# A change to a kernel

A Trainium2 kernel in raw Bass. Each change is traced through the code before it is run; then its result is given, and at the end why.

## The inputs

The reference program's inputs, by name, type and shape:

~~~text
L0_attn_x: float32 [2, 1024, 1024]
L0_attn_wq_a: float32 [256, 1024]
L0_attn_q_a_ln_w: float32 [256]
L0_attn_wq_b: float32 [4096, 256]
L0_attn_wkv_a: float32 [128, 1024]
L0_attn_kv_a_ln_w: float32 [64]
L0_attn_wkv_b: float32 [6144, 64]
L0_attn_wo: float32 [1024, 4096]
L0_ffn_weight: float32 [1024, 1024]
L0_ffn_bias: float32 [1024]
L0_ffn_lora_A: float32 [3, 16, 1024]
L0_ffn_lora_B: float32 [3, 1024, 16]
L0_ffn_lora_start_indices: int32 [4]
~~~

## The kernel

This version passes the check below. Parts that the changes do not touch are left out, as marked.

~~~python
import itertools
from contextlib import ExitStack
import numpy as np
import concourse.bass as bass
from concourse import mybir
ALU = mybir.AluOpType
ACT = mybir.ActivationFunctionType
AX_X = mybir.AxisListType.X
F32 = mybir.dt.float32
F32R = mybir.dt.float32r
BF16 = mybir.dt.bfloat16
I32 = mybir.dt.int32
P = 128
BANK = 512
B, S, D = 2, 1024, 1024
T = B * S
NT = T // P
DT = D // P
H = 32
PAIRS = H // 2
# ... lines 21 to 40 left out
class Ctx:
    def __init__(self, nc, stack):
        self.nc, self.stack, self.homes = nc, stack, {}
    def sb(self, name, shape, dt=F32):
        tile = self.stack.enter_context(self.nc.sbuf_tensor(name, shape, dt))
        self.homes[name] = self.nc.sbuf_base - 4 * int(np.prod(shape[1:]))
        return tile
    def ps(self, name, shape, dt=F32):
        return self.stack.enter_context(self.nc.psum_tensor(name, shape, dt))
    def sem(self, name):
        return self.stack.enter_context(self.nc.semaphore(name))
def steady(eng, body, steps, lead, lag=0, start=None):
    first = 4
    rounds = (steps - lead) // 2
    for n in range(-lead if start is None else start, first):
        body(n, n % 2, lambda m, n=n: 0 <= n + m < steps)
    with eng.Fori(first // 2, rounds) as r:
# ... lines 58 to 64 left out
def later(n, least):
    return not isinstance(n, int) or n >= least
def constants_phase(nc, k):
    with ExitStack() as stack:
# ... lines 69 to 72 left out
        def _(pool):
            nc.gpsimd.memset(k.ident[:], 0.0).then_inc(cleared, 1)
            nc.gpsimd.memset(k.eps_ln[:], LN_EPS)
            nc.gpsimd.memset(k.eps_rms[:], RMS_EPS)
            pool.wait_ge(cleared, 1)
            nc.gpsimd.affine_select(out=k.ident[:], in_=k.ident[:], compare_op=ALU.not_equal, fill=1.0, base=0,
# ... lines 79 to 98 stand in the diff
        nc.vector.bn_stats(self.st[:, j, 6:12], self.xt[:, j, 512:1024]).then_inc(self.stats, 1)
        dve.wait_ge(self.stats, n + 1)
        dve.sem_inc(self.passed, 1)
        nc.vector.bn_aggr(self.mv[:, j, :], self.st[:, j, :]).then_inc(self.var, 1)
    def root_of(self, nc, act, eps, n, j):
        act.wait_ge(self.var, n + 1)
        nc.scalar.activation(self.std[:, j, :], self.mv[:, j, 1:2], ACT.Sqrt, bias=eps, scale=1.0).then_inc(self.root, 1)
# ... lines 106 to 108 left out
    def normalise(self, nc, dve, n, j):
        self.invert(nc, dve, n, j)
        dve.wait_ge(self.inv, n + 1)
        nc.vector.tensor_scalar(self.xn[:, j, :], self.xt[:, j, :], self.mv[:, j, 0:1], self.rstd[:, j, :],
                                ALU.subtract, ALU.mult).then_inc(self.normed, 1)
    def turn(self, nc, pe, ident, n, j):
        pe.wait_ge(self.normed, n + 1)
        for g in range(2):
            if later(n, 1):
                pe.wait_ge(self.lo, n * 2 + g - 1)
            for q in range(4):
                ins = nc.tensor.transpose(self.ps[:, g, q * P:(q + 1) * P],
                                          self.xn[:, j, (4 * g + q) * P:(4 * g + q + 1) * P], ident[:])
            ins.then_inc(self.turned, 1)
    def split_hi(self, nc, act, n, j, product, per_tile):
        if later(n, 2):
            act.wait_ge(product, (n - 1) * per_tile)
        for g in range(2):
            act.wait_ge(self.turned, n * 2 + g + 1)
            nc.scalar.activation(self.xT[:, j, HI, 4 * g:4 * g + 4, :], self.ps[:, g, :].rearrange("p (a b) -> p a b", a=4),
                                 ACT.Copy).then_inc(self.hi, 1)
    def split_lo(self, nc, dve, n, j):
        for g in range(2):
            dve.wait_ge(self.hi, n * 2 + g + 1)
            nc.vector.tensor_tensor(self.xT[:, j, LO, 4 * g:4 * g + 4, :].rearrange("p a b -> p (a b)"), self.ps[:, g, :],
                                    self.xT[:, j, HI, 4 * g:4 * g + 4, :].rearrange("p a b -> p (a b)").bitcast(F32),
                                    ALU.subtract).then_inc(self.lo, 1)
def loads_of(n, j):
    return (n - j) * 8 + 16
SLOTS = 4
PIECES = B * DT
AHEAD = DT + 2
def ffn_steps(eng, step):
    def has(n):
        return lambda m: n + m < NT
    step(1, 1, 0, range(DT, AHEAD), has(1))
    for n in range(2, NT // 2):
        step(n, n % 2, 0, range(n + DT, n + DT + 1), has(n))
    with eng.Fori(NT // 4, NT // 2 - 2) as r:
        for j in range(2):
# ... lines 149 to 162 stand in the diff
            lora_a = c.sb("lora_a", [GATED, D])
            lora_b = c.sb("lora_b", [GATED, D])
            gated = c.sb("gated", [GATED, B, D])
            starts = c.sb("starts", [GATED, STARTS], I32)
            startf = c.sb("startf", [GATED, STARTS])
            hit = c.sb("hit", [GATED, B, STARTS])
            count = c.sb("count", [GATED, B])
            wanted = c.sb("wanted", [GATED, 1])
            chosen = c.sb("chosen", [GATED, B])
# ... lines 172 to 178 stand in the diff
        with_bias, product, result = c.sem(tag + "with_bias"), c.sem(tag + "product"), c.sem(tag + "result")
        stored = [c.sem(tag + f"stored{j}") for j in range(2)]
        block = stack.enter_context(nc.Block())
        def piece_ready(eng, i):
            if w_d is None:
# ... lines 184 to 189 stand in the diff
                                 ALU.subtract).then_inc(w_lo[i % 2], 1)
        @block.sync
        def _(sp):
            def load_x(m, jm):
                sp.dma_start(f.xt[:, jm, :], src_d[bass.ds(m * P, P), :]).then_inc(f.x_in[jm], 16)
            def load_w(i):
                src = sum_d[i * P:(i + 1) * P, :] if w_d is None else w_d[:, (i % DT) * D:(i % DT + 1) * D]
                sp.dma_start(w_in[:, i % SLOTS, :], src).then_inc(w_loaded[i % SLOTS], 16)
            def renew(i):
                if w_d is not None:
                    sp.wait_ge(summed, i + 1)
                    sp.dma_start(sum_d[i * P:(i + 1) * P, :], w_in[:, i % SLOTS, :]).then_inc(w_stored[i % SLOTS], 16)
                i = i - 1
                if 0 <= i < PIECES - SLOTS:
                    sp.wait_ge(w_lo[i % 2], i // 2 + 1)
# ... lines 205 to 221 stand in the diff
                    sp.wait_ge(f.normed, i)
                    sp.wait_ge(with_bias, i)
                    load_x(i + 1, (i + 1) % 2)
            def step(n, j, b, pieces, has):
                if not later(n, 2):
                    sp.wait_ge(result, 2)
                    sp.dma_start(dst_d[0:P, :], xo[:, 0, :]).then_inc(stored[0], 16)
                if has(3):
                    sp.wait_ge(f.normed, n + 2)
                    sp.wait_ge(with_bias, n + 2)
                    load_x(n + 3, (j + 1) % 2)
# ... lines 233 to 235 left out
                sp.dma_start(dst_d[bass.ds(n * P, P), :], xo[:, j, :]).then_inc(stored[j], 16)
            ffn_steps(sp, step)
            for j in range(2):
                sp.wait_ge(stored[j], 16 * NT // 2)
            if w_d is not None:
                for j in range(SLOTS):
                    sp.wait_ge(w_stored[j], 16 * PIECES // SLOTS)
        @block.gpsimd
        def _(pool):
            def add_bias(n, j):
                pool.wait_ge(f.x_in[j], loads_of(n, j))
                if later(n, 2):
                    pool.wait_ge(stored[j], (n - j) * 8)
                nc.gpsimd.tensor_tensor(xo[:, j, :], f.xt[:, j, :], bias_half[:], ALU.add).then_inc(with_bias, 1)
# ... lines 250 to 252 left out
                        pool.wait_ge(w_hi, i + 1)
                        low(nc.gpsimd, i)
            if w_d is not None:
                for a in range(ADAPTERS):
# ... lines 257 to 262 stand in the diff
            pieces_low(range(4, DT))
            def step(n, j, b, pieces, has):
                pieces_low(pieces)
                if has(1):
                    add_bias(n + 1, (j + 1) % 2)
            ffn_steps(pool, step)
        @block.scalar
# ... lines 270 to 280 stand in the diff
                pieces_hi([i])
                if i in (4, 5):
                    f.root_of(nc, act, k.eps_ln[:], i - 2, i % 2)
            def step(n, j, b, pieces, has):
                if has(1):
                    f.split_hi(nc, act, n + 1, (j + 1) % 2, product, 2)
                pieces_hi(pieces)
                if has(2) and later(n, 2):
                    f.root_of(nc, act, k.eps_ln[:], n + 2, j)
            ffn_steps(act, step)
        @block.tensor
        def _(pe):
            def outer_products(i):
                if w_d is None:
# ... lines 295 to 299 left out
                if i % DT == 0:
                    pe.wait_ge(gate, i // DT + 1)
                for half in range(2):
                    ins = nc.tensor.matmul(ps_w[:, half, :], gated[:, i // DT, (i % DT) * P:(i % DT + 1) * P],
                                           lora_b[:, half * BANK:(half + 1) * BANK], start=True, stop=True)
# ... lines 305 to 309 left out
            for i in range(DT):
                if i + 2 <= DT:
                    outer_products(i + 2)
                pe.wait_ge(w_hi, i + 1)
                pe.wait_ge(w_lo[i % 2], i // 2 + 1)
                for tile in range(2):
                    pe.wait_ge(f.lo, tile * 2 + 2)
                    for half in range(2):
                        for n, (a, m) in enumerate(PASSES):
                            ins = nc.tensor.matmul(psy[:, tile, half, :], f.xT[:, tile, a, i, :],
                                                   weff[:, 0, m, i, half * BANK:(half + 1) * BANK],
                                                   start=(i == 0 and n == 0), stop=(i == DT - 1 and n == 2))
                        if i == DT - 1:
                            ins.then_inc(product, 1)
            def step(n, j, b, pieces, has):
                if has(1):
                    f.turn(nc, pe, k.ident, n + 1, (j + 1) % 2)
                for i in pieces:
                    if i > DT:
                        outer_products(i)
                if later(n, 2):
                    pe.wait_ge(f.lo, n * 2 + 2)
                    pe.wait_ge(result, n * 2 - 2)
                    if b == 1:
                        pe.wait_ge(w_lo[0], PIECES // 2)
                        pe.wait_ge(w_lo[1], PIECES // 2)
                    for half in range(2):
                        for i, (a, m) in enumerate(PASSES):
                            for dt in range(DT):
                                ins = nc.tensor.matmul(psy[:, j, half, :], f.xT[:, j, a, dt, :],
                                                       weff[:, b, m, dt, half * BANK:(half + 1) * BANK],
                                                       start=(i == 0 and dt == 0), stop=(i == 2 and dt == DT - 1))
                        ins.then_inc(product, 1)
            ffn_steps(pe, step)
        @block.vector
        def _(dve):
            def make_pieces(pieces):
                for i in pieces:
                    if w_d is not None:
                        dve.wait_ge(w_loaded[i % SLOTS], 16 * (i // SLOTS + 1))
                        dve.wait_ge(outer, i + 1)
                        nc.vector.tensor_tensor(w_in[:, i % SLOTS, :], ps_w[:].rearrange("p a n -> p (a n)"),
                                                w_in[:, i % SLOTS, :], ALU.add).then_inc(summed, 1)
# ... lines 353 to 370 left out
            def results(n, j):
                dve.wait_ge(with_bias, n + 1)
                for half in range(2):
                    dve.wait_ge(product, n * 2 + half + 1)
                    w = slice(half * BANK, (half + 1) * BANK)
                    nc.vector.scalar_tensor_tensor(out=xo[:, j, w], in0=psy[:, j, half, :], scalar=0.5,
# ... lines 377 to 390 stand in the diff
                gate_of(1)
            dve.wait_ge(bias_in, 16)
            nc.vector.tensor_scalar(bias_half[:], bias_half[:], 0.5, None, ALU.mult).then_inc(halved, 1)
            for i in range(2, DT):
                make_pieces([i])
                if i in (3, 4):
                    f.stats_of(nc, dve, i - 1, (i - 1) % 2, loads_of(i - 1, (i - 1) % 2))
                if i in (5, 6):
                    dve.wait_ge(f.turned, 2 * (i - 4))
                    f.normalise(nc, dve, i - 3, (i - 3) % 2)
            def step(n, j, b, pieces, has):
                if not later(n, 2):
# ... lines 403 to 406 left out
                if has(2) and later(n, 2):
                    f.stats_of(nc, dve, n + 2, j, loads_of(n + 2, j))
                    dve.wait_ge(f.turned, n * 2 + 2)
# ... lines 410 to 415 stand in the diff
        self.wpe = c.sb("wpe", [P, 2, QRT, ROPE])
        self.wq = c.sb("wq", [P, 2, 2, QRT, QHD], F32R)
        self.q = c.sb("q", [P, 2, 2, S], F32R)
        self.f_done, self.f_hi, self.f_split = c.sem("f_done"), c.sem("f_hi"), c.sem("f_split")
        self.q_done, self.q_copied = c.sem("q_done"), c.sem("q_copied")
        self.rope_parts, self.roped = c.sem("rope_parts"), c.sem("roped")
        self.q_hi, self.q_lo = c.sem("q_hi"), c.sem("q_lo")
# ... lines 423 to 442 left out
    def copy(self, nc, act, bank, qf, swapped, number):
        act.wait_ge(self.q_done, number + 1)
        if later(number, 2):
# ... lines 446 to 464 left out
def latents_phase(nc, k, src_d, args, ahead, v_d):
    wa_d, lnw_d, cos_d, sin_d = args
    wa_v = wa_d.rearrange("p (a n) -> p a n", a=DT)
    tag = "l_"
    with ExitStack() as stack:
        c = Ctx(nc, stack)
        f = Front(c, tag)
        wa_in = c.sb("wa_in", [P, DT, LAT])
        wa = c.sb("wa", [P, 2, DT, LAT], F32R)
        lnw = c.sb("lnw", [P, QR + KVR])
        cos = c.sb("l_cos", [P, NT, ROPE])
        sin = c.sb("l_sin", [P, NT, ROPE])
# ... lines 477 to 484 left out
        psl = c.ps("psl", [P, 2, BANK])
        ps2 = c.ps("ps2", [P, 2, BANK])
        psq = c.ps("psq", [P, 2, BANK])
# ... lines 488 to 493 left out
        w_loaded = [c.sem(f"l_w_loaded{g}") for g in range(4)]
        w_hi, w_lo = c.sem("l_w_hi"), c.sem("l_w_lo")
        small_in, scaled = c.sem("l_small_in"), c.sem("l_scaled")
        mask_cleared, mask_made = c.sem("mask_cleared"), c.sem("mask_made")
        product, rooted, inverted = c.sem("l_product"), c.sem("l_rooted"), c.sem("l_inverted")
# ... lines 499 to 503 left out
        def _(sp):
            for m in range(2):
                sp.dma_start(f.xt[:, m, :], src_d[m * P:(m + 1) * P, :]).then_inc(f.x_in[m], 16)
                for g in (2 * m, 2 * m + 1):
                    sp.dma_start(wa_in[:, 2 * g:2 * g + 2, :], wa_v[:, 2 * g:2 * g + 2, :]).then_inc(w_loaded[g], 16)
# ... lines 509 to 511 left out
            def step(n, j, has):
                if has(2):
                    sp.wait_ge(f.normed, n + 1)
                    sp.dma_start(f.xt[:, j, :], src_d[bass.ds((n + 2) * P, P), :]).then_inc(f.x_in[j], 16)
# ... lines 516 to 525 left out
            steady(sp, step, NT, 2, 2, start=0)
            for j in range(2):
                sp.wait_ge(k.v_stored[j], 8 * NT)
        @block.gpsimd
        def _(pool):
            for g in range(4):
                pool.wait_ge(w_hi, g + 1)
                nc.gpsimd.tensor_tensor(wa[:, LO, 2 * g:2 * g + 2, :], wa_in[:, 2 * g:2 * g + 2, :],
                                        wa[:, HI, 2 * g:2 * g + 2, :].bitcast(F32), ALU.subtract).then_inc(w_lo, 1)
# ... lines 535 to 549 left out
        def _(act):
            def weights_hi(g):
                act.wait_ge(w_loaded[g], 16)
                nc.scalar.activation(wa[:, HI, 2 * g:2 * g + 2, :], wa_in[:, 2 * g:2 * g + 2, :], ACT.Copy).then_inc(w_hi, 1)
            def step(n, j, has):
                if not later(n, -1):
# ... lines 556 to 558 left out
                if has(0):
                    act.wait_ge(product, n + 1)
                    if later(n, 2):
# ... lines 562 to 568 left out
                    nc.scalar.activation(rms[:, j, 0:1], ss[:, j, 0:1], ACT.Sqrt, bias=k.eps_rms[:], scale=1.0 / QR)
                    nc.scalar.activation(rms[:, j, 1:2], ss[:, j, 1:2], ACT.Sqrt, bias=k.eps_rms[:], scale=1.0 / KVR).then_inc(rooted, 1)
                if has(3):
                    f.root_of(nc, act, k.eps_ln[:], n + 3, jm)
                if has(2):
                    f.split_hi(nc, act, n + 2, j, product, 1)
# ... lines 575 to 579 left out
                if has(3):
                    if later(n, -1):
                        act.wait_ge(f.turned, n * 2 + 4)
                    act.wait_ge(shifted, n + 4)
                    nc.scalar.activation(f.xn[:, jm, :], f.xt[:, jm, :], ACT.Identity, bias=shift[:, jm, :],
# ... lines 585 to 595 left out
            unrolled(step, NT, 3, 1)
        @block.tensor
        def _(pe):
            def step(n, j, has):
                if has(1):
                    f.turn(nc, pe, k.ident, n + 1, (j + 1) % 2)
                if has(0):
                    if not later(n, 1):
                        pe.wait_ge(w_hi, 4)
                    pe.wait_ge(f.lo, n * 2 + 2)
                    if later(n, 2):
                        pe.wait_ge(latent, n - 1)
                    for i, (a, m) in enumerate(PASSES):
                        if m == LO and not later(n, 1):
                            pe.wait_ge(w_lo, 4)
                        for dt in range(DT):
                            ins = nc.tensor.matmul(psl[:, j, 0:LAT], f.xT[:, j, a, dt, :], wa[:, m, dt, :],
                                                   start=(i == 0 and dt == 0), stop=(i == 2 and dt == DT - 1))
                    ins.then_inc(product, 1)
                if has(-1):
                    jm = (j + 1) % 2
                    pe.wait_ge(latent, n)
                    if later(n, 3):
# ... lines 619 to 634 left out
            unrolled(step, NT, 2, 1)
        @block.vector
        def _(dve):
            def step(n, j, has):
                jm = (j + 1) % 2
                if has(3):
                    f.stats_of(nc, dve, n + 3, jm, loads_of(n + 3, jm))
                if not later(n, 1) and n == 0:
# ... lines 643 to 645 left out
                if has(0):
# ... lines 647 to 650 left out
                    if later(n, 2):
                        dve.wait_ge(turned2, n - 1)
                        dve.wait_ge(k.v_stored[j], loads_of(n - 2, j))
# ... lines 654 to 665 left out
                if has(3):
                    if later(n, -1):
# ... lines 668 to 680 left out
                if not later(n, folded_in + 2) and n == folded_in + 1:
                    for e in range(2):
                        queries.split_fold_lo(nc, dve, psq[:, e, :], e, e + 1)
            steady(dve, step, NT, 3, 1)
# ... lines 685 to 702 left out
class Round:
    def __init__(self, it, first=False, last=False):
        self.it, self.first, self.last = it, first, last
# ... lines 706 to 726 left out
                latest[bank] = job, n, s
def rounds(eng, body):
    body(Round(0, first=True))
    with eng.Fori(1, PAIRS - 1) as it:
# ... lines 731 to 737 stand in the diff
        spots = [("keyT", 0), ("keyT", split), ("q", 0), ("q", split)] + [("prob", split * i) for i in range(4)]
        spots += [("pT", split * i) for i in (0, 1, 2, 3, 6, 7, 4, 5)]
        self.w_in = [at(f"o_w_in{j}", "qnT", row * j, [P, D]) for j in range(SLOTS)]
        self.w = [at(f"o_w{i}", home, skip, [P, 2, D], F32R) for i, (home, skip) in enumerate(spots)]
        self.o_in = at("o_in", "wo", 0, [P, PAIRS, P])
        self.o = [at("o_o0", "qnT", row * SLOTS, [P, 2, PAIRS, P], F32R), at("o_o1", "val", 0, [P, 2, PAIRS, P], F32R)]
        self.x_in = [at("o_x_in0", "cosT", 0, [P, D]), at("o_x_in1", "sinT", 0, [P, D])]
        self.y = [at("o_y0", "mask", 0, [P, D]), at("o_y1", "wq", 0, [P, D])]
        self.ps = psS
        self.src_d, self.dst_d, self.wvo_d = src_d, dst_d, wvo_d
        self.oT_v = oT_d.rearrange("(a p) t -> p a t", p=P)
        self.w_loaded = [c.sem(f"o_w_loaded{j}") for j in range(SLOTS)]
        self.w_hi, self.w_lo = c.sem("o_w_hi"), c.sem("o_w_lo")
        self.o_loaded = [c.sem(f"o_loaded{h}") for h in range(2)]
# ... lines 752 to 758 stand in the diff
        for pair in pairs:
            if pair >= SLOTS:
                sp.wait_ge(self.w_lo, pair - SLOTS + 1)
            sp.dma_start(self.w_in[pair % SLOTS][:], self.wvo_d[pair * P:(pair + 1) * P, :]).then_inc(self.w_loaded[pair % SLOTS], 16)
    def load_outputs(self, sp, n):
# ... lines 764 to 769 stand in the diff
                self.load_outputs(sp, n + 1)
            if has(0):
# ... lines 772 to 784 stand in the diff
    def weights_hi(self, nc, act, pairs):
        for pair in pairs:
            if pair in (0, 1, 8, 9):
                self.outputs_hi(nc, act, pair // 8, pair // 8, pair % 2)
            act.wait_ge(self.w_loaded[pair % SLOTS], 16 * (pair // SLOTS + 1))
            nc.scalar.activation(self.w[pair][:, HI, :], self.w_in[pair % SLOTS][:], ACT.Copy).then_inc(self.w_hi, 1)
    def scalar_steps(self, nc, act):
        def step(n, j, has):
            if has(1) and later(n, 1):
                jm = (j + 1) % 2
# ... lines 795 to 800 stand in the diff
        nc.vector.tensor_tensor(self.o[j][:, LO, self.half_of(h), :], self.o_in[:, self.half_of(h), :],
                                self.o[j][:, HI, self.half_of(h), :].bitcast(F32), ALU.subtract).then_inc(self.o_lo, 1)
    def weights_lo(self, nc, dve, pairs):
        for pair in pairs:
# ... lines 805 to 807 left out
            nc.vector.tensor_tensor(self.w[pair][:, LO, :], self.w_in[pair % SLOTS][:], self.w[pair][:, HI, :].bitcast(F32),
                                    ALU.subtract).then_inc(self.w_lo, 1)
    def vector_steps(self, nc, dve):
        def step(n, j, has):
            if has(1) and later(n, 1):
# ... lines 813 to 818 stand in the diff
                    dve.wait_ge(self.y_stored[j], (n - j) * 8)
                for half in range(2):
                    x = slice(half * BANK, (half + 1) * BANK)
                    dve.wait_ge(self.product, n * 2 + half + 1)
                    nc.vector.tensor_tensor(self.y[j][:, x], self.ps[:, j, x], self.x_in[j][:, x], ALU.add).then_inc(self.result, 1)
        output_steps(dve, step)
    def tensor_steps(self, nc, pe):
        behind = 8
        for p in range(PAIRS + behind):
            for tile, pair in ((0, p), (1, p - behind)):
                if not 0 <= pair < PAIRS:
                    continue
                pe.wait_ge(self.o_lo, 2 * tile + 2 * pair // PAIRS + 1)
                pe.wait_ge(self.w_lo, pair + 1)
                for half in range(2):
                    x = slice(half * BANK, (half + 1) * BANK)
                    for i, (a, m) in enumerate(PASSES):
                        ins = nc.tensor.matmul(self.ps[:, tile, x], self.o[tile][:, a, pair, :], self.w[pair][:, m, x],
                                               start=(pair == 0 and i == 0), stop=(pair == PAIRS - 1 and i == 2))
                    if pair == PAIRS - 1:
                        ins.then_inc(self.product, 1)
        def step(n, j, has):
            if has(0) and later(n, 2):
                pe.wait_ge(self.o_lo, n * 2 + 2)
                pe.wait_ge(self.result, n * 2 - 2)
                for half in range(2):
                    x = slice(half * BANK, (half + 1) * BANK)
                    for pair in range(PAIRS):
                        for i, (a, m) in enumerate(PASSES):
                            ins = nc.tensor.matmul(self.ps[:, j, x], self.o[j][:, a, pair, :], self.w[pair][:, m, x],
                                                   start=(pair == 0 and i == 0), stop=(pair == PAIRS - 1 and i == 2))
                    ins.then_inc(self.product, 1)
        output_steps(pe, step)
def attention_phase(nc, k, args, oT_d, rinv_d, wvo_d, v_d, src_d, dst_d):
    wn_d, wpe_d, wv_d, wo_d = args
    with ExitStack() as stack:
# ... lines 855 to 859 left out
        wo = c.sb("wo", [P, 2, D])
        wvo = c.sb("wvo", [P, BANK])
# ... lines 862 to 868 left out
        psS = c.ps("psS", [P, 2, 2 * BANK])
        psV = c.ps("psV", [P, 4, BANK])
        wo_in, v_in = c.sem("wo_in"), [c.sem(f"v_in{b}") for b in range(B)]
        scored, maxed, allowed, exped, turned = c.sem("scored"), c.sem("maxed"), c.sem("allowed"), c.sem("exped"), c.sem("p_turned")
        zeroed, recip, r_turned = c.sem("zeroed"), c.sem("recip"), c.sem("r_turned")
        r_stored, r_loaded = c.sem("r_stored"), [c.sem(f"r_loaded{ch}") for ch in range(2)]
# ... lines 875 to 881 stand in the diff
            return pT[:, e, t0:t1, CHUNK:S]
        qf, swapped = spare(0, 0, 2), spare(0, 2, 4)
        o_raw, o_scale = spare(1, 0, 2), spare(1, 2, 4)
        def place(n):
            t, size = n // 2, (n // 2 + 1) * P
            if t < 4:
                return psS[:, n % 4 // 2, n % 2 * BANK:n % 2 * BANK + size]
            x = P if t == 4 else 0
            return psS[:, n % 2, x:x + size]
# ... lines 891 to 898 left out
        def upper(bank):
            return (cosT, sinT)[bank // 2][0:KVR, bank % 2 * BANK:(bank % 2 + 1) * BANK]
# ... lines 901 to 903 left out
        def _(sp):
# ... lines 905 to 911 left out
            for j in range(2):
                sp.wait_ge(k.v_stored[j], 8 * NT)
# ... lines 914 to 918 left out
            def turn_scales(it, ch, s):
# ... lines 920 to 922 left out
                for g in range(BLOCKS):
                    if g == BLOCKS - 1 and later(step, 1):
# ... lines 925 to 931 left out
            def store_o(it, ch, s):
                b, pair = s % 2, it + s // 2
                sp.wait_ge(scaled, (it * 2 + s) * 2 + ch + 1)
                sp.dma_start(oT_d[bass.ds(pair * P, P), b * S + ch * CHUNK:b * S + (ch + 1) * CHUNK], o_raw[:, ch, :]).then_inc(o_stored[ch], 16)
            def store_w(it, s):
                half, pair = s % 2, it + s // 2
                sp.wait_ge(w_copied, it * 2 + s + 1)
                sp.dma_start(wvo_d[bass.ds(pair * P, P), half * BANK:(half + 1) * BANK],
                             wvo[:]).then_inc(w_stored, 16)
            def body(r):
                for job, n, s in r.jobs(SP_STEP):
# ... lines 943 to 954 left out
                    if r.last and s == 0 and (job, n) == ("X", 1):
                        sp.wait_ge(q_done, 4 * units)
                        sp.wait_ge(w_stored, 16 * (units - 2))
                        output.load_weights(sp, range(SLOTS))
                    if r.last and s == 0 and (job, n) == ("Y", 1):
                        sp.wait_ge(w_done, units)
                        sp.wait_ge(o_stored[0], 16 * (units - 1))
                        output.load_outputs(sp, 0)
                    if r.last and s == 1 and job == "Z":
                        sp.wait_ge(output.o_lo, 2)
                        output.load_outputs(sp, 1)
                        output.load_weights(sp, range(SLOTS, 2 * SLOTS))
            rounds(sp, body)
            sp.wait_ge(w_stored, 16 * units)
            output.load_weights(sp, range(2 * SLOTS, PAIRS))
            for ch in range(2):
                sp.wait_ge(o_stored[ch], 16 * units)
            output.sync_steps(sp)
        @block.tensor
        def _(pe):
            def vacated(it, users):
                for bank, job, n, s in users:
                    if job == "V":
                        pe.wait_ge(evicted, (it * 2 + s) * 4 + bank + 1)
                    elif job == "Q":
                        pe.wait_ge(q_copied, (it * 2 + s) * 4 + n + 1)
                    elif job == "W":
                        pe.wait_ge(w_copied, it * 2 + s + 1)
                    else:
                        pe.wait_ge(f_split, folds(it, n, s))
# ... lines 985 to 988 left out
            def scores(it, n, s):
                step, t, e, b = it * 2 + s, n // 2, n % 2, s % 2
                if later(step * TILES + emptied(n), 1):
# ... lines 992 to 995 left out
                cut = BANK - P if t == 4 else BANK
                slot, start = (n % 4 // 2, n % 2 * BANK) if t < 4 else (n % 2, P if t == 4 else 0)
                pieces = [(0, min(width, cut))] + ([(cut, width)] if width > cut else [])
                for x0, x1 in pieces:
                    x1 = max(x1, x0 + 2 * P)
                    for i, (a, m) in enumerate(PASSES):
                        ins = nc.tensor.matmul(psS[:, slot, start + x0:start + x1], q[:, e, a, t * P:(t + 1) * P],
                                               k.keyT[:, m, b * S + x0:b * S + x1], start=(i == 0), stop=(i == 2))
                ins.then_inc(scored, 1)
            def values(it, kt, s):
                step, b = it * 2 + s, s % 2
                if kt == 0:
                    pe.wait_ge(turned, step * TILES + TILES)
                    if not later(step, 2):
# ... lines 1010 to 1019 left out
            def fold_output(it, s):
# ... lines 1021 to 1023 left out
                for e in range(2):
                    ins = nc.tensor.matmul(psV[e * KVR:(e + 1) * KVR, 2, :], wv[:, e, :], wo[:, e, half * BANK:(half + 1) * BANK],
                                           start=True, stop=True)
                ins.then_inc(w_done, 1)
            def body(r):
                for (job, n, s), users in r.bank_users(PE_STEP):
                    vacated(r.it, users)
# ... lines 1031 to 1046 left out
        def _(act):
            def copy_queries(it, n, s):
                queries.copy(nc, act, psV[:, n, :], qf[:, n % 2, :], swapped[:, n % 2, :], (it * 2 + s) * 4 + n)
            def query_hi(it, n, s):
                step, row = it * 2 + s, (4 * (n // 2) + 3) * 2 + n % 2
                act.wait_ge(queries.roped, step * 4 + n + 1)
                if later(step, 1):
                    act.wait_ge(scored, (step - 1) * TILES + row + 1)
                queries.high(nc, qf[:, n % 2, :], n)
            def exponentials(it, n, s):
                step, width = it * 2 + s, (n // 2 + 1) * P
                act.wait_ge(maxed, step * TILES + n + 1)
                if n % 8 == 0 and later(step, 2):
                    act.wait_ge(recip, step * 2 - 3 + n // 8)
                row = prob[:, n % RING, 0:width]
                nc.scalar.activation(row, row, ACT.Exp, bias=negmax[:, n % 8:n % 8 + 1], scale=-1.0,
                                     accum_out=rowsum[:, column(n, s):column(n, s) + 1]).then_inc(exped, 1)
            def copy_output_weights(it, s):
                act.wait_ge(w_done, it * 2 + s + 1)
                if later(it * 2 + s, 1):
                    act.wait_ge(w_stored, it * 32 + s * 16)
                nc.scalar.activation(wvo[:], psV[:, 2, :], ACT.Copy).then_inc(w_copied, 1)
            def evict_values(it, bank, s):
                step = it * 2 + s
                act.wait_ge(valued, step * QT + QT)
                if later(step, 1):
                    act.wait_ge(evicted, step * 4 + bank - 3)
                nc.scalar.activation(upper(bank), psV[KVR:P, bank, :], ACT.Copy).then_inc(copied, 1)
            def body(r):
                for job, n, s in r.jobs(ACT_STEP):
# ... lines 1077 to 1084 left out
                    elif job == "O":
                        if r.last and s == 1 and n == 0:
                            act.wait_ge(scored, TILES * units)
                            output.weights_hi(nc, act, range(SLOTS))
                            act.wait_ge(turned, TILES * units)
                            output.weights_hi(nc, act, range(SLOTS, 2 * SLOTS))
# ... lines 1091 to 1094 left out
            output.weights_hi(nc, act, range(2 * SLOTS, 14))
            for ch in range(2):
                act.wait_ge(o_stored[ch], 16 * units)
            output.weights_hi(nc, act, range(14, PAIRS))
            output.scalar_steps(nc, act)
        @block.vector
        def _(dve):
            def maxima(it, n, s):
                li, width = (it * 2 + s) * TILES + n, (n // 2 + 1) * P
                dve.wait_ge(scored, li + 1)
                if later(li, RING):
                    dve.wait_ge(turned, li - RING + 1)
                dve.sem_inc(allowed, 1)
                nc.vector.tensor_tensor_reduce(out=prob[:, n % RING, 0:width], in0=place(n), in1=k.mask[:, S - width:S],
                                               scale=-1.0, scalar=LARGEST, op0=ALU.add, op1=ALU.min,
                                               accum_out=negmax[:, n % 8:n % 8 + 1]).then_inc(maxed, 1)
            def transposes(it, n, s):
                step, t, width = it * 2 + s, n // 2, (n // 2 + 1) * P
                dve.wait_ge(exped, step * TILES + n + 1)
                if later(step, 1):
                    dve.wait_ge(valued, (step - 1) * QT + t + 1)
                nc.vector.transpose(pT[:, n % 2, t, 0:width], prob[:, n % RING, 0:width]).then_inc(turned, 1)
            def row_scales(it, ch, s):
# ... lines 1118 to 1120 left out
                if later(number, 1):
# ... lines 1122 to 1124 left out
                if later(number, 4):
                    dve.wait_ge(r_stored, number * 64 - 192)
                nc.vector.transpose(rinvT[:, x // QT, :], rinv[:]).then_inc(r_turned, 1)
            def join_values(it, bank, s):
                step = it * 2 + s
                dve.wait_ge(copied, step * 4 + bank + 1)
                if later(step, 1):
# ... lines 1132 to 1140 left out
            def body(r):
                for job, n, s in r.jobs(DVE_STEP):
# ... lines 1143 to 1148 left out
                    elif job == "O":
                        if r.last and s == 1 and n == 0:
                            output.weights_lo(nc, dve, range(2 * SLOTS))
# ... lines 1152 to 1155 left out
            output.weights_lo(nc, dve, range(2 * SLOTS, PAIRS))
            output.vector_steps(nc, dve)
# ... lines 1158 to 1188 left out
def output_steps(eng, step):
    steady(eng, step, NT, 1, 1, start=0)
def macaron_block(nc, x, wa, lnw, wn, wpe, wv, wo, cos, sin, cosT, sinT, w, bias, lora_a, lora_b, starts, out):
    x1_d = nc.dram_tensor("x1", (T, D), F32).ap()
    x2_d = nc.dram_tensor("x2", (T, D), F32).ap()
    oT_d = nc.dram_tensor("oT", (PAIRS * P, T), F32).ap()
    rinv_d = nc.dram_tensor("row_scales", (2 * PAIRS, 2 * S), F32).ap()
    v_d = nc.dram_tensor("values", (T, KVR), F32).ap()
    wvo_d = nc.dram_tensor("wvo_fold", (PAIRS * P, D), F32).ap()
    sum_d = nc.dram_tensor("w_sum", (PIECES * P, D), F32).ap()
    with ExitStack() as stack:
        c = Ctx(nc, stack)
        k = Shared()
        k.ident = c.sb("ident", [P, P])
        k.eps_ln = c.sb("eps_ln", [P, 1])
# ... lines 1204 to 1209 stand in the diff
            k.keyT = ci.sb("keyT", [P, 2, T], F32R)
            k.queries, k.homes = Queries(ci), ci.homes
            k.cosT, k.sinT = ci.sb("cosT", [P, S]), ci.sb("sinT", [P, S])
            k.mask = ci.sb("mask", [P, S])
# ... lines 1214 to 1220 stand in the diff
    import math
    dim, base, factor, beta_fast, beta_slow, orig_max = ROPE, 10000.0, 128.0, 32.0, 1.0, 2048
    def corr_dim(r):
        return dim * math.log(orig_max / (r * 2 * math.pi)) / (2 * math.log(base))
# ... lines 1225 to 1236 left out
def kernel(**inputs):
# ... lines 1238 to 1242 left out
    wq_b = get("L0_attn_wq_b").reshape(PAIRS, 2, QHD, QR)
    wkv_b = get("L0_attn_wkv_b").reshape(PAIRS, 2, NOPE + VD, KVR)
# ... lines 1245 to 1248 left out
    blank_rows = _np.zeros((ADAPTERS, 32 - RANK, D), _np.float32)
    data = {
        "x": get("L0_attn_x").reshape(T, D),
        "wa": _np.concatenate([get("L0_attn_wq_a"), wkv_a[:KVR], wkv_a[KVR:][halves]], 0).T.reshape(DT, P, LAT).transpose(1, 0, 2).reshape(P, DT * LAT),
        "lnw": _np.concatenate([get("L0_attn_q_a_ln_w"), get("L0_attn_kv_a_ln_w")]),
        "wn": _np.concatenate([wq_b[:, :, :NOPE], wkv_b[:, :, :NOPE]], 3).transpose(0, 2, 1, 3).reshape(PAIRS, NOPE, 2 * (QR + KVR)),
        "wpe": wq_b[:, :, NOPE:][:, :, halves].reshape(PAIRS, 2, ROPE, QRT, P).transpose(0, 4, 1, 3, 2).reshape(PAIRS, P, 2 * QRT * ROPE),
        "wv": wkv_b[:, :, NOPE:].transpose(0, 2, 1, 3).reshape(PAIRS, VD, 2 * KVR),
        "wo": get("L0_attn_wo").T.reshape(PAIRS, 2, VD, D).transpose(0, 2, 1, 3).reshape(PAIRS, VD, 2 * D),
# ... lines 1258 to 1260 left out
        "w": get("L0_ffn_weight").T.reshape(DT, P, D).transpose(1, 0, 2).reshape(P, DT * D),
        "bias": get("L0_ffn_bias"),
        "lora_a": _np.concatenate([get("L0_ffn_lora_A"), blank_rows], 1).reshape(GATED, D),
        "lora_b": _np.concatenate([get("L0_ffn_lora_B").transpose(0, 2, 1), blank_rows], 1).reshape(GATED, D),
# ... lines 1265 to 1272 left out
    args.append(nc.dram_tensor("out_0", (T, D), F32, kind="ExternalOutput").ap())
    macaron_block(nc, *args)
    r = _run(nc, [arrays], core_ids=[0])
    return r.results[0]["out_0"].reshape(B, S, D)
~~~

## The check

Each version is built for the chip and then run in the instruction-level simulator with its race detector on. The run must end, and the outputs must be finite and agree with the reference within bounds. A version can fail by a data race, a semaphore race, a deadlock, NaN or inf, wrong values, a read of memory that it has not written, or a refusal by the build. The simulator fills memory that was never written with NaN and refuses most reads of bytes that still belong to an earlier tile.

## Change 1, to the kernel above

~~~diff
--- before.py
+++ after.py
@@ -79,20 +79,26 @@
                                     pattern=[[-1, P]], channel_multiplier=1).then_inc(made, 1)
             pool.wait_ge(made, 1)
 class Front:
-    def __init__(self, c, tag):
-        self.xt = c.sb(tag + "xt", [P, 2, D])
-        self.xn = c.sb(tag + "xn", [P, 2, D])
-        self.xT = c.sb(tag + "xT", [P, 2, 2, DT, P], F32R)
+    def __init__(self, c, tag, overlaid=False):
+        if not overlaid:
+            self.xt = c.sb(tag + "xt", [P, 2, D])
+            self.xn = c.sb(tag + "xn", [P, 2, D])
+            self.turns_into(c, tag)
         self.st = c.sb(tag + "st", [P, 2, 12])
         self.mv = c.sb(tag + "mv", [P, 2, 2])
         self.std = c.sb(tag + "std", [P, 2, 1])
         self.rstd = c.sb(tag + "rstd", [P, 2, 1])
-        self.ps = c.ps(tag + "ps_xT", [P, 2, BANK])
         self.x_in = [c.sem(tag + f"x_in{j}") for j in range(2)]
         self.stats, self.var, self.root = c.sem(tag + "stats"), c.sem(tag + "var"), c.sem(tag + "root")
         self.passed = c.sem(tag + "passed")
         self.inv, self.normed = c.sem(tag + "inv"), c.sem(tag + "normed")
         self.turned, self.hi, self.lo = c.sem(tag + "turned"), c.sem(tag + "hi"), c.sem(tag + "lo")
+    def place(self, nc, tag, offset):
+        self.xt = nc.alloc_sbuf_tensor_at(tag + "xt", [P, 2, D], F32, offset=offset)
+        self.xn = nc.alloc_sbuf_tensor_at(tag + "xn", [P, 2, D], F32, offset=offset + 8 * D)
+    def turns_into(self, c, tag):
+        self.xT = c.sb(tag + "xT", [P, 2, 2, DT, P], F32R)
+        self.ps = c.ps(tag + "ps_xT", [P, 2, BANK])
     def stats_of(self, nc, dve, n, j, loads):
         dve.wait_ge(self.x_in[j], loads)
         nc.vector.bn_stats(self.st[:, j, 0:6], self.xt[:, j, 0:512])
@@ -149,14 +155,21 @@
             step(r * 2 + j, j, 1, (), lambda m: True)
     for n in range(NT - 4, NT):
         step(n, n % 2, 1, (), has(n))
-def ffn_phase(nc, tag, k, src_d, dst_d, bias_d, sum_d, w_d=None, adapters=None):
+def ffn_phase(nc, tag, k, src_d, dst_d, bias_d, sum_d, w_d=None, adapters=None, early=None):
     with ExitStack() as stack:
         c = Ctx(nc, stack)
+        if early is None:
+            w_in = c.sb(tag + "w_in", [P, SLOTS, D])
+            f = Front(c, tag)
+            w_loaded = [c.sem(tag + f"w_loaded{j}") for j in range(SLOTS)]
+        else:
+            c.sb(tag + "early", [P, SLOTS + 4, D])
+            assert c.homes[tag + "early"] == early.home
+            w_in, f, w_loaded = early.w_in, early.front, early.w_loaded
+            f.turns_into(c, tag)
+        xo = c.sb(tag + "xo", [P, 2, D])
+        bias_half = c.sb(tag + "bias_half", [P, D])
         weff = c.sb(tag + "weff", [P, B, 2, DT, D], F32R)
-        bias_half = c.sb(tag + "bias_half", [P, D])
-        w_in = c.sb(tag + "w_in", [P, SLOTS, D])
-        f = Front(c, tag)
-        xo = c.sb(tag + "xo", [P, 2, D])
         psy = c.ps(tag + "psy", [P, 2, 2, BANK])
         if w_d is not None:
             ps_w = c.ps(tag + "ps_w", [P, 2, BANK])
@@ -172,7 +185,6 @@
             starts_in, a_in, b_in = c.sem("starts_in"), c.sem("lora_a_in"), c.sem("lora_b_in")
             numbered, chain, gate = c.sem("numbered"), c.sem("chain"), c.sem("gate")
         bias_in, halved = c.sem(tag + "bias_in"), c.sem(tag + "halved")
-        w_loaded = [c.sem(tag + f"w_loaded{j}") for j in range(SLOTS)]
         w_stored = [c.sem(tag + f"w_stored{j}") for j in range(SLOTS)]
         outer, summed, w_hi = c.sem(tag + "outer"), c.sem(tag + "summed"), c.sem(tag + "w_hi")
         w_lo = [c.sem(tag + f"w_lo{j}") for j in range(2)]
@@ -184,6 +196,10 @@
                 eng.wait_ge(w_loaded[i % SLOTS], 16 * (i // SLOTS + 1))
             else:
                 eng.wait_ge(summed, i + 1)
+        def vacated(eng):
+            if early is not None:
+                for j in range(2):
+                    eng.wait_ge(early.x_stored[j], 16 * NT // 2)
         def low(engine, i):
             b, dt = i // DT, i % DT
             engine.tensor_tensor(weff[:, b, LO, dt, :], w_in[:, i % SLOTS, :], weff[:, b, HI, dt, :].bitcast(F32),
@@ -205,17 +221,21 @@
                     if w_d is not None:
                         sp.wait_ge(w_stored[i % SLOTS], 16 * (i // SLOTS + 1))
                     load_w(i + SLOTS)
-            load_x(0, 0)
+            if early is None:
+                load_x(0, 0)
             if w_d is not None:
                 a_d, b_d, starts_d = adapters
                 sp.dma_start(starts[:], starts_d.rearrange("(a n) -> a n", a=1).to_broadcast([GATED, STARTS])).then_inc(starts_in, 16)
                 sp.dma_start(lora_a[:], a_d[:, :]).then_inc(a_in, 16)
                 sp.dma_start(lora_b[:], b_d[:, :]).then_inc(b_in, 16)
-            load_w(0)
-            load_x(1, 1)
+            if early is None:
+                load_w(0)
+                load_x(1, 1)
+            vacated(sp)
             sp.dma_start(bias_half[:], bias_d.rearrange("(a n) -> a n", a=1).to_broadcast([P, D])).then_inc(bias_in, 16)
-            for i in range(1, SLOTS):
-                load_w(i)
+            if early is None:
+                for i in range(1, SLOTS):
+                    load_w(i)
             for i in range(DT):
                 renew(i)
                 if i in (1, 2):
@@ -257,6 +277,7 @@
                     nc.gpsimd.memset(wanted[32 * a:32 * a + 32, :], float(a + 2)).then_inc(numbered, 1)
             pieces_low([0])
             pool.wait_ge(halved, 1)
+            vacated(pool)
             add_bias(0, 0)
             pieces_low([2])
             add_bias(1, 1)
@@ -270,11 +291,15 @@
         def _(act):
             def pieces_hi(pieces):
                 for i in pieces:
+                    if early is not None and i == 1:
+                        vacated(act)
                     piece_ready(act, i)
                     nc.scalar.activation(weff[:, i // DT, HI, i % DT, :], w_in[:, i % SLOTS, :], ACT.Copy).then_inc(w_hi, 1)
-            f.root_of(nc, act, k.eps_ln[:], 0, 0)
+            if early is None:
+                f.root_of(nc, act, k.eps_ln[:], 0, 0)
             pieces_hi([0])
-            f.root_of(nc, act, k.eps_ln[:], 1, 1)
+            if early is None:
+                f.root_of(nc, act, k.eps_ln[:], 1, 1)
             for n in range(2):
                 f.split_hi(nc, act, n, n, product, 2)
             for i in range(1, DT):
@@ -377,14 +402,17 @@
                                                          in1=xo[:, j, w], op0=ALU.mult, op1=ALU.add).then_inc(result, 1)
             if w_d is not None:
                 choose()
-            f.stats_of(nc, dve, 0, 0, loads_of(0, 0))
-            f.normalise(nc, dve, 0, 0)
+            if early is None:
+                f.stats_of(nc, dve, 0, 0, loads_of(0, 0))
+                f.normalise(nc, dve, 0, 0)
             if w_d is not None:
                 gate_of(0)
             make_pieces([0])
-            f.stats_of(nc, dve, 1, 1, loads_of(1, 1))
+            if early is None:
+                f.stats_of(nc, dve, 1, 1, loads_of(1, 1))
             f.split_lo(nc, dve, 0, 0)
-            f.normalise(nc, dve, 1, 1)
+            if early is None:
+                f.normalise(nc, dve, 1, 1)
             make_pieces([1])
             f.split_lo(nc, dve, 1, 1)
             if w_d is not None:
@@ -410,6 +438,22 @@
                     f.normalise(nc, dve, n + 2, j)
                 results(n, j)
             ffn_steps(dve, step)
+class Early:
+    def __init__(self, c, sum_d):
+        self.sum_d = sum_d
+        self.front = Front(c, "f2_", overlaid=True)
+        self.home = -(-c.nc.sbuf_base // 32) * 32
+        self.w_in = c.nc.alloc_sbuf_tensor_at("f2_w_in", [P, SLOTS, D], F32, offset=self.home)
+        self.front.place(c.nc, "f2_", self.home + 4 * D * SLOTS)
+        self.w_loaded = [c.sem(f"f2_w_loaded{j}") for j in range(SLOTS)]
+        self.x_stored = [c.sem(f"o_y_stored{j}") for j in range(2)]
+    def load_weights(self, sp):
+        for i in range(SLOTS):
+            sp.dma_start(self.w_in[:, i, :], self.sum_d[i * P:(i + 1) * P, :]).then_inc(self.w_loaded[i], 16)
+    def load_tokens(self, sp, src_d):
+        for n in range(2):
+            sp.wait_ge(self.x_stored[n], 16)
+            sp.dma_start(self.front.xt[:, n, :], src_d[n * P:(n + 1) * P, :]).then_inc(self.front.x_in[n], 16)
 class Queries:
     def __init__(self, c):
         self.wn = c.sb("wn", [64, 2, QR + KVR])
@@ -731,7 +775,7 @@
         body(Round(it))
     body(Round(PAIRS - 1, last=True))
 class Output:
-    def __init__(self, nc, c, homes, psS, src_d, dst_d, oT_d, wvo_d):
+    def __init__(self, nc, c, homes, psS, src_d, dst_d, oT_d, wvo_d, early, eps):
         def at(name, home, skip, shape, dt=F32):
             return nc.alloc_sbuf_tensor_at(name, shape, dt, offset=homes[home] + skip)
         row, split = 4 * D, 8 * D
@@ -752,7 +796,8 @@
         self.o_hi, self.o_lo = c.sem("o_hi"), c.sem("o_lo")
         self.x_loaded = [c.sem(f"o_x_loaded{j}") for j in range(2)]
         self.product, self.result = c.sem("o_product"), c.sem("o_result")
-        self.y_stored = [c.sem(f"o_y_stored{j}") for j in range(2)]
+        self.y_stored = early.x_stored
+        self.early, self.eps = early, eps
     def half_of(self, h):
         return slice(h * PAIRS // 2, (h + 1) * PAIRS // 2)
     def load_weights(self, sp, pairs):
@@ -764,6 +809,8 @@
         for h in range(2):
             sp.dma_start(self.o_in[:, self.half_of(h), :], self.oT_v[:, self.half_of(h), bass.ds(n * P, P)]).then_inc(self.o_loaded[h], 16)
     def sync_steps(self, sp):
+        sp.wait_ge(self.w_lo, PAIRS)
+        self.early.load_weights(sp)
         def step(n, j, has):
             if has(1) and later(n, 1):
                 sp.wait_ge(self.o_lo, n * 2 + 2)
@@ -772,13 +819,14 @@
                 if later(n, 2):
                     sp.wait_ge(self.result, n * 2 - 2)
                 sp.dma_start(self.x_in[j][:], self.src_d[bass.ds(n * P, P), :]).then_inc(self.x_loaded[j], 16)
+                if not later(n, NT) and n == NT - 1:
+                    sp.wait_ge(self.product, 2 * NT - 2)
+                    self.early.load_tokens(sp, self.dst_d)
             if has(-1):
                 sp.wait_ge(self.result, n * 2)
                 jm = (j + 1) % 2
                 sp.dma_start(self.dst_d[bass.ds((n - 1) * P, P), :], self.y[jm][:]).then_inc(self.y_stored[jm], 16)
         output_steps(sp, step)
-        for j in range(2):
-            sp.wait_ge(self.y_stored[j], 16 * NT // 2)
     def outputs_hi(self, nc, act, n, j, h):
         act.wait_ge(self.o_loaded[h], n * 16 + 16)
         nc.scalar.activation(self.o[j][:, HI, self.half_of(h), :], self.o_in[:, self.half_of(h), :], ACT.Copy).then_inc(self.o_hi, 1)
@@ -795,6 +843,9 @@
                 act.wait_ge(self.product, n * 2)
                 for h in range(2):
                     self.outputs_hi(nc, act, n + 1, jm, h)
+            if not later(n, NT) and n == NT - 1:
+                for m in range(2):
+                    self.early.front.root_of(nc, act, self.eps[:], m, m)
         output_steps(act, step)
     def outputs_lo(self, nc, dve, n, j, h):
         dve.wait_ge(self.o_hi, n * 2 + h + 1)
@@ -813,6 +864,10 @@
                 jm = (j + 1) % 2
                 for h in range(2):
                     self.outputs_lo(nc, dve, n + 1, jm, h)
+            if not later(n, NT) and n == NT - 1:
+                for m in range(2):
+                    self.early.front.stats_of(nc, dve, m, m, loads_of(m, m))
+                    self.early.front.normalise(nc, dve, m, m)
             if has(0):
                 dve.wait_ge(self.x_loaded[j], loads_of(n, j))
                 if later(n, 2):
@@ -875,7 +930,7 @@
         valued, copied, evicted, scaled = c.sem("valued"), c.sem("copied"), c.sem("evicted"), c.sem("scaled")
         o_stored = [c.sem(f"o_stored{ch}") for ch in range(2)]
         w_done, w_copied, w_stored = c.sem("w_done"), c.sem("w_copied"), c.sem("w_stored")
-        output = Output(nc, c, {**k.homes, **c.homes}, psS, src_d, dst_d, oT_d, wvo_d)
+        output = Output(nc, c, {**k.homes, **c.homes}, psS, src_d, dst_d, oT_d, wvo_d, k.early, k.eps_ln)
         units = 2 * PAIRS
         block = stack.enter_context(nc.Block())
         def spare(e, t0, t1):
@@ -1204,6 +1259,7 @@
         k.eps_rms = c.sb("eps_rms", [P, 1])
         constants_phase(nc, k)
         ffn_phase(nc, "f1_", k, x, x1_d, bias, sum_d, w, (lora_a, lora_b, starts))
+        k.early = Early(c, sum_d)
         with ExitStack() as inner:
             ci = Ctx(nc, inner)
             k.qnT = ci.sb("qnT", [P, 2, QRT, T], F32R)
@@ -1214,7 +1270,7 @@
             k.wn_in, k.tab_in, k.v_stored = ci.sem("wn_in"), ci.sem("tab_in"), [ci.sem(f"v_stored{j}") for j in range(2)]
             latents_phase(nc, k, x1_d, (wa, lnw, cos, sin), (wn, wpe, cosT, sinT), v_d)
             attention_phase(nc, k, (wn, wpe, wv, wo), oT_d, rinv_d, wvo_d, v_d, x1_d, x2_d)
-        ffn_phase(nc, "f2_", k, x2_d, out, bias, sum_d)
+        ffn_phase(nc, "f2_", k, x2_d, out, bias, sum_d, early=k.early)
 class Shared:
     pass
 def rope_tables():
~~~

### Trace

1. Hunks in order.
 - `Front`: `overlaid` leaves out xt, xn, xT and the PSUM tile; `place` sets xt and xn at an offset, and `turns_into` makes xT and ps.
 - `ffn_phase`: `early` argument; SBUF order becomes w_in, Front (or a 32 KiB `early` tile), xo, bias_half, weff. w_loaded comes from `early`, and `vacated` waits on `x_stored`.
 - `ffn_phase` engines: SP skips load_x(0), load_x(1) and load_w(0..3). Pool and ACT gain `vacated`. ACT skips two roots; DVE skips two stats/normalise pairs.
 - `Early`: w_in, xt and xn at `home`, its own semaphores, two loaders.
 - `Output`: y_stored becomes `early.x_stored`, SP loads ahead, ACT and DVE gain early steps at n = 15, and the final y_stored wait goes.
 - `macaron_block`: creates `Early` between f1 and the inner phases and passes it on.

2. Which bytes does `Early` share? `self.home = -(-c.nc.sbuf_base // 32) * 32` is taken after f1 is released. The next tile made is `k.qnT`, at that base. f2_w_in takes home+0 to 16 KiB, xt 16 to 24 KiB, xn 24 to 32 KiB. `Output.w_in` is at qnT + 4096·j, so 0 to 16 KiB. `o_o0` is at `row * SLOTS` = 16 KiB with 2·16·128·4 = 16 KiB. The overlay is therefore exactly w_in on w_in, xt on o[0] HI and xn on o[0] LO (taking HI as index 0). In f2 the `early` tile is 8·4 KiB, and the assertion compares its home with the saved one; the inner stack has ended by then. The builder's handling of `alloc_sbuf_tensor_at` is unseen; `Output` already uses it to overlay tiles.

3. Can the early weight load hit weights still in use? `sp.wait_ge(self.w_lo, PAIRS)` needs 16 increments, each on a DVE subtract that reads w_in and w[pair] HI. HI is made by the ACT copy of the same slot, so both readers of all four slots have finished. The source sum_d was stored in f1, whose SP waits `w_stored[j], 16 * PIECES // SLOTS` before ending. Closed.

4. Does that wait block the pipeline? All 16 pairs are loaded before `output.sync_steps(sp)`. DVE makes lo 8..15 before `vector_steps`, from ACT's hi. The outputs_hi calls for pairs 8 and 9 need tile 1, loaded at job Z. None of these needs an x_in load or a store that comes later on SP. No cycle.

5. Is o[0] free when tokens load? `output_steps` runs `steady` with steps 16, lead 1: n = 0..3 plain, then r from 2 up to rounds = 15//2 = 7, so n = 4..13, leaving n = 14, 15 and the trailing 16 as integers (the tail is left out, but the lag argument is 1). `not later(n, NT) and n == NT - 1` is false for a register and true only at 15. There SP waits product ≥ 30. Each tile adds two, PE matmuls complete in program order, and 30 is tiles 0..14. The last even tile is 14, so the last reader of o[0] has finished. The last writer is earlier still: its o_lo was awaited by PE. At n = 15 `has(1)` is false, so nothing rewrites it.

6. Can SP hang at product ≥ 30? Before it, SP waits result ≥ 28 for x_in[1] (tiles 0..13). PE tile 14 needs o_lo 30 and result ≥ 26. DVE made o_lo for tile 14 in its step 13. The store of tile 13 was issued in SP's step 14. Satisfiable.

7. Is the x2 data there? `self.x_stored[n], 16` covers tiles 0 and 1. Could a later store supply part of the 16? DVE waits `(n - j) * 8` = 16 before writing y[0] for tile 2, so the second increment follows the complete first. The same holds for y[1]. The full 16 means landed, as the Trainium skill's DMA page states for completion semaphores. Closed.

8. DVE at n = 15: stats_of(0) waits x_in[0] ≥ 16, bn_aggr adds var, normalise needs the root. ACT at n = 15 runs root_of(0) on var ≥ 1 and root_of(1) on var ≥ 2. DVE's stats(1) follows normalise(0), which needs only root 1. No cycle. xn is written after x_in, hence after product 30. Then result 15 follows: y_stored[1] ≥ 112 is seven odd stores (1..13), already issued; x_loaded for 15 was issued before load_tokens. SP's store of tile 14 follows load_tokens and needs result 30, which DVE gave in step 14. Closed.

9. With the final wait removed, which y reads may still run in f2? y0 lies in `mask`, y1 in `wq`. From home in f2: early 0–32 KiB, xT 32–48, xo 48–56, bias 56–60, weff 60–188. The constants are left out; taking QRT = 2, keyT is 32–48, wn, wpe and wq follow (wq near 51–56), q to about 72, cosT and sinT to about 80, mask about 80–84. So y1 lies under xo and y0 under weff HI pieces 4 and 5 of batch 0.

10. Who writes there first? xo: Pool's add_bias, after `vacated(pool)`; DVE's results wait with_bias, which follows. weff: ACT's piece 0 goes to 60–64 KiB before `vacated(act)`, clear of both y tiles. Piece 1 onward waits 128 on both semaphores, and 8 stores × 16 = 128 is reached. LO piece 0 starts 32 KiB higher, at 92 KiB, clear too. Later LO pieces wait w_hi ≥ 2, hence vacated. A larger qnT moves y further up, still clear of piece 0. xT, written early, ends at 48 KiB. bias_half is loaded by SP after `vacated(sp)`.

11. Do x2 reads in f2 follow? load_x(2) onward stands after `vacated(sp)` in SP's order, and all 16 stores have finished. Because x_stored lives in the outer context, late increments do not land on a reused semaphore.

12. Counts in f2: normed stands at 2, stats and var at 2, x_in at 16 each. The first turns find normed 1 and 2. Later stats_of(2) waits loads_of(2,0) = 32: one early load plus one load_x. normalise(2) waits turned 2 before rewriting xn[0]. w_loaded starts at 16, and load_w(4) brings 32, matching `16 * (i // SLOTS + 1)`. `add_bias(0, 0)` reads xt through the same Front object.

13. PSUM: for the `Early` Front, `turns_into` makes ps only in f2, so attention's eight banks (psS 4, psV 4) stay free of it. The persistent addition is about 128 bytes of statistics and a few semaphores.

14. The riskiest access is the token load over o[0], closed by `sp.wait_ge(self.product, 2 * NT - 2)`; next the unwaited y stores, closed by `vacated` on SP, Pool and ACT. What remains open is the builder's placed allocation and the hidden constants. The printed lines forecast a pass.

Verdict before the run: it passes the check (chance of passing: 82 in 100).

### Result

The version passed the check. It also gave the right result on a Trainium2 chip.

## Why change 1 passed

A near version read memory that it had not written, or went out of bounds:

~~~text
RuntimeError: Attempt to read data for sbuf tensor o_y1_3600 (id: 102) accessed memory that's potentially conflicting with
  - f2_weff (line 45, 
~~~

From that version to this one:

~~~diff
--- before.py
+++ after.py
@@ -168,7 +168,7 @@
             w_in, f, w_loaded = early.w_in, early.front, early.w_loaded
             f.turns_into(c, tag)
+        xo = c.sb(tag + "xo", [P, 2, D])
+        bias_half = c.sb(tag + "bias_half", [P, D])
         weff = c.sb(tag + "weff", [P, B, 2, DT, D], F32R)
-        bias_half = c.sb(tag + "bias_half", [P, D])
-        xo = c.sb(tag + "xo", [P, 2, D])
         psy = c.ps(tag + "psy", [P, 2, 2, BANK])
         if w_d is not None:
@@ -197,4 +197,8 @@
             else:
                 eng.wait_ge(summed, i + 1)
+        def vacated(eng):
+            if early is not None:
+                for j in range(2):
+                    eng.wait_ge(early.x_stored[j], 16 * NT // 2)
         def low(engine, i):
             b, dt = i // DT, i % DT
@@ -228,11 +232,9 @@
                 load_w(0)
                 load_x(1, 1)
+            vacated(sp)
             sp.dma_start(bias_half[:], bias_d.rearrange("(a n) -> a n", a=1).to_broadcast([P, D])).then_inc(bias_in, 16)
             if early is None:
                 for i in range(1, SLOTS):
                     load_w(i)
-            else:
-                for j in range(2):
-                    sp.wait_ge(early.x_stored[j], 16 * NT // 2)
             for i in range(DT):
                 renew(i)
@@ -276,4 +278,5 @@
             pieces_low([0])
             pool.wait_ge(halved, 1)
+            vacated(pool)
             add_bias(0, 0)
             pieces_low([2])
@@ -289,4 +292,6 @@
             def pieces_hi(pieces):
                 for i in pieces:
+                    if early is not None and i == 1:
+                        vacated(act)
                     piece_ready(act, i)
                     nc.scalar.activation(weff[:, i // DT, HI, i % DT, :], w_in[:, i % SLOTS, :], ACT.Copy).then_inc(w_hi, 1)
~~~

The easiest place to break is the end of attention. `sync_steps` no longer waits for the `y_stored` DMAs, so f2 can start while they still read `o_y0` and `o_y1`.

The near version put `weff` directly after xT and waited on `x_stored` on SP alone. That held back ACT only from piece 4, which needs `load_w(4)`: the early weights were already loaded, so `pieces_hi` could fill `weff` HI pieces 0 to 3 without SP. The message names a read of `o_y1` conflicting with `f2_weff`. It is cut before any instruction, so the writer is likely that ACT copy. With QRT = 2, `wq`, which holds y1, falls under those first pieces.

Here `xo` and `bias_half` come before `weff`, moving piece 0 12 KiB up. Piece 0 therefore needs no wait, and `xo` takes the place over y1. ACT calls `vacated(act)` before piece 1, Pool calls `vacated(pool)` before `add_bias(0, 0)` writes `xo`, and SP calls `vacated(sp)` before the `bias_half` load. Each waits for 128 on both semaphores, eight stores of 16.

The deciding rule comes from code and message: every engine that first writes reused bytes must itself be ordered after the last read. The DMA page adds that only the full count shows a DMA has finished. The near version on a chip: not run.

The trace in hindsight. Steps 9 and 10 decided it: they set the unwaited y stores against the new layout and found the first writer on each engine behind `vacated`, with piece 0 clear at 60 to 64 KiB. 

Step 9 rested on left-out constants ("taking QRT = 2") and step 2 on HI being index 0. Step 14 ranked the o[0] load above the y stores; the near version failed at the latter. The run settles the doubt over `alloc_sbuf_tensor_at`, whose placement the builder accepted, and that the layout is clean with the hidden constants; it does not print their values.

To carry over. When a phase stops waiting for its last output DMAs so that the next can start early, lay the next phase's buffers over the source tiles still being read and check that each engine that first writes there is ordered after those DMAs, by its own wait or by waiting for a signal that follows such a wait; a wait on the SP queue alone does not hold back ACT or Pool in work whose inputs are already loaded.
